# A change to a kernel

A Trainium2 kernel in raw Bass. Each change is traced through the code before it is run; then its result is given, and at the end why.

## The inputs

From the reference program:

~~~python
kernel_name = 'mk_xattn_ffn_d1_seqx_r4_735e3a'
~~~

The reference program's inputs, by name, type and shape:

~~~text
x: float32 [64, 128, 256]
ctx_1024: float32 [64, 128, 256]
mask_Bx1x1xS2_if1: int32 [64, 1, 1, 128]
L0_xattn_Wv: float32 [256, 256]
L0_xattn_bv: float32 [256]
L0_xattn_Wk: float32 [256, 256]
L0_xattn_bk: float32 [256]
L0_xattn_Wq: float32 [256, 256]
L0_xattn_bq: float32 [256]
L0_xattn_Wo: float32 [256, 256]
L0_xattn_bo: float32 [256]
L0_ffn_W1: float32 [256, 1024]
L0_ffn_b1: float32 [1024]
L0_ffn_W2: float32 [1024, 256]
L0_ffn_b2: float32 [256]
~~~

## The kernel

This version passes the check below. Parts that the changes do not touch are left out, as marked.

~~~python
import numpy as np
import concourse.bass as bass
from concourse import mybir
from contextlib import ExitStack
B, S, E, HEADS, F = 64, 128, 256, 16, 1024
D = E // HEADS
P = 128
GB = 2
T = GB * S
GROUPS = B // GB
KT = E // P
FT = F // P
HH = P // D
QUADS = HEADS // 4
EPS = 1e-5
MASKED = float(np.float32(-1e20))
SCORE_SCALE = 1.0 / float(np.sqrt(D))
PAIRS = ((0, 0), (0, 1), (1, 0), (0, 2), (1, 1), (2, 0))
ROWS_PRODUCTS = len(PAIRS) * D
# ... lines 20 to 26 stand in the diff
        self.pair, self.k, self.in_loop = pair, k, in_loop
    def has(self, stage):
        return self.in_loop or 0 <= self.k - LAG[stage] < GROUPS
    def before(self):
        return Step(self.pair, self.k - 1, self.in_loop)
    def parity(self, stage):
        return (self.k - LAG[stage]) % 2
    def group(self, stage):
        return self.pair * 2 + (self.k - LAG[stage])
    def count(self, stage, per, done):
        return self.pair * (2 * per) + (per * (self.k - LAG[stage]) + done)
    def count_alternate(self, stage, per, done):
        return self.pair * per + (per * ((self.k - LAG[stage]) // 2) + done)
def split3(value):
    parts, rest = [], np.float32(value)
    for _ in range(3):
        bits = np.array(rest, np.float32).view(np.uint32).astype(np.uint64)
        bits = ((bits + 0x7FFF + ((bits >> 16) & 1)) & 0xFFFF0000).astype(np.uint32)
        part = bits.view(np.float32)
        parts.append(float(part))
        rest = np.float32(rest - part)
    return parts
def build(nc, x, ctx_t, mask, wq, wk, wv, wo, w1, w2, bq, bk, bv, bo, b1, b2, out):
# ... lines 50 to 52 left out
    out_g = out.rearrange("(g j) p e -> g p j e", j=GB)
    mask_g = mask.rearrange("(g j) a b k -> g (a b) (j k)", j=GB)
    ctx = ExitStack()
    with ctx:
        def sb(name, shape, dt=fp32):
            return ctx.enter_context(nc.sbuf_tensor(name, shape, dt))
        def sem(name):
            return ctx.enter_context(nc.semaphore(name))
# ... lines 61 to 64 left out
        bq_col, bk_col, b1_col = sb("bq_col", [P, KT]), sb("bk_col", [P, KT]), sb("b1_col", [P, FT])
        bv_row, bo_row, b2_row = sb("bv_row", [P, 1, E]), sb("bo_row", [P, 1, E]), sb("b2_row", [P, 1, E])
        ident = sb("ident", [P, P])
        ident_bf = sb("ident_bf", [P, P], bf16)
        minus_half = sb("minus_half", [P, GB])
        x_in = [sb(f"x_in{i}", [P, GB, E]) for i in range(2)]
        n_stats, n_mv = sb("n_stats", [P, GB, 6]), sb("n_mv", [P, GB, 2])
        n_var, n_rstd = sb("n_var", [P, GB]), sb("n_rstd", [P, GB])
        xn = sb("xn", [P, GB, E])
# ... lines 74 to 87 stand in the diff
        probs = sb("probs", [P, HEADS, S])
# ... lines 89 to 95 stand in the diff
        x2T_hi, x2T_lo = sb("x2T_hi", [P, KT, T], f32r), sb("x2T_lo", [P, KT, T], f32r)
        hid = [sb(f"hid{i}", [P, 2, T]) for i in range(2)]
        hid_hi, hid_lo = sb("hid_hi", [P, FT, T], f32r), sb("hid_lo", [P, FT, T], f32r)
        scores = [ctx.enter_context(nc.psum_tensor(f"scores{i}", [P, HEADS // 2, S], fp32)) for i in range(2)]
        attn_ps = ctx.enter_context(nc.psum_tensor("attn_ps", [P, QUADS, S], fp32))
# ... lines 101 to 107 stand in the diff
        n_bn, n_ag, n_var_done, n_pow = sem("n_bn"), sem("n_ag"), sem("n_var_done"), sem("n_pow")
        xn_done, xnT_mm, xnT_hi_done, xnT_lo_done = sem("xn_done"), sem("xnT_mm"), sem("xnT_hi_done"), sem("xnT_lo_done")
        keep_done, mask_parts_done = sem("keep_done"), sem("mask_parts_done")
        ctx_hi_done, ctx_lo_done = sem("ctx_hi_done"), sem("ctx_lo_done")
        q_mm, k_mm, v_mm = sem("q_mm"), sem("k_mm"), sem("v_mm")
        q_out, k_out, q_hi_done, k_hi_done = sem("q_out"), sem("k_out"), sem("q_hi_done"), sem("k_hi_done")
        q_split, k_split, v_done = sem("q_split"), sem("k_split"), sem("v_done")
        q_rows_in, k_rows_in = [sem("q_rows_in0"), sem("q_rows_in1")], [sem("k_rows_in0"), sem("k_rows_in1")]
        scores_mm, max_done, max_split, maxT_mm, max_rows_done = sem("scores_mm"), sem("max_done"), sem("max_split"), sem("maxT_mm"), sem("max_rows_done")
        max_rows_in, shifted_mm, probs_done, attn_mm, attn_out = sem("max_rows_in"), sem("shifted_mm"), sem("probs_done"), sem("attn_mm"), sem("attn_out")
        packed = sem("packed")
        recip_done, attn_norm, attn_split, o_mm = sem("recip_done"), sem("attn_norm"), sem("attn_split"), sem("o_mm")
        res_bias, x2_done, x2_bias_done = sem("res_bias"), sem("x2_done"), sem("x2_bias_done")
        c_bn, c_ag, c_var_done, c_pow = sem("c_bn"), sem("c_ag"), sem("c_var_done"), sem("c_pow")
        x2n_done, x2T_mm, x2T_hi_done, x2T_lo_done = sem("x2n_done"), sem("x2T_mm"), sem("x2T_hi_done"), sem("x2T_lo_done")
        hid_mm, hid_out, hid_hi_done, hid_lo_done = sem("hid_mm"), sem("hid_out"), sem("hid_hi_done"), sem("hid_lo_done")
        f_mm, y_done = sem("f_mm"), sem("y_done")
        act_passed, sp_passed, pool_passed, dve_passed, pe_passed = sem("act_passed"), sem("sp_passed"), sem("pool_passed"), sem("dve_passed"), sem("pe_passed")
        def alone(eng, passed, semaphore, value):
            if isinstance(value, int):
                if value > 0:
                    eng.wait_ge(semaphore, value)
# ... lines 130 to 139 stand in the diff
            here = [(st, f) for f in FILLS[:names.index(name)] if f[2] == me[2] and st.has(f[1])]
            prev, back = st, []
            while not here and not back:
                prev = prev.before()
                if not prev.in_loop and prev.k < 0:
                    return
                back = [(prev, f) for f in FILLS if f[2] == me[2] and prev.has(f[1])]
            at, f = (here or back)[-1]
# ... lines 148 to 160 stand in the diff
        def _(sp):
            def load_group(st):
                group, par = st.group("N"), st.parity("N")
                if st.in_loop or st.k > 1:
# ... lines 165 to 176 left out
            for t, v in ((bq_col, bq), (bk_col, bk), (b1_col, b1)):
                sp.dma_start(t[:, :], v).then_inc(consts_loaded, 16)
            for t, v in ((bv_row, bv), (bo_row, bo), (b2_row, b2)):
                sp.dma_start(t[:, 0, :], v.to_broadcast((P, E))).then_inc(consts_loaded, 16)
            def run_step(st):
# ... lines 182 to 217 stand in the diff
                                     k_parts[:, kp, :, :].rearrange("p a t -> p (a t)")).then_inc(k_rows_in[par], 16)
                if st.has("B"):
# ... lines 220 to 230 stand in the diff
        def _(pool):
            for t in (ident, ident_bf):
                nc.gpsimd.memset(t[:, :], 0.0).then_inc(ident_zeroed, 1)
            pool.wait_ge(ident_zeroed, 2)
            for t in (ident, ident_bf):
                nc.gpsimd.affine_select(out=t[:, :], in_=t[:, :], compare_op=ALU.not_equal, fill=1.0, base=0,
                                        pattern=[[-1, P]], channel_multiplier=1).then_inc(consts_set, 1)
            pair_of_ones = float(np.array([0x3F803F80], np.uint32).view(np.float32)[0])
# ... lines 239 to 249 stand in the diff
                    if st.k == LAG["C"]:
                        pool.wait_ge(consts_loaded, 6 * 16)
# ... lines 252 to 265 stand in the diff
                    alone(pool, pool_passed, attn_norm, st.count("C", 1, 1))
                    alone(pool, pool_passed, o_mm, st.count("C", 1, 0))
                    nc.gpsimd.tensor_scalar(attn_hi[:, :, :], numer[:, :, :], 1.0, 1.0, ALU.mult,
                                            ALU.mult).then_inc(attn_split, 1)
# ... lines 270 to 364 stand in the diff
                    raw = w_raw[:, c0:c0 + w_cols[n]]
                    dve.wait_ge(w_loaded, 6 * 16)
                    nc.vector.tensor_copy(w_hi[n][:, :], raw).then_inc(w_split_hi, 1)
# ... lines 368 to 370 left out
            def run_step(st):
                def statistics(stage, src, stats, mv, var, bn, ag, var_done):
                    for j in range(GB):
                        nc.vector.bn_stats(stats[:, j, :], src[:, j, :]).then_inc(bn, 1)
                    for j in range(GB):
                        alone(dve, dve_passed, bn, st.count(stage, GB, GB))
                        nc.vector.bn_aggr(mv[:, j, :], stats[:, j, :]).then_inc(ag, 1)
                    dve.wait_ge(ag, st.count(stage, GB, GB))
                    nc.vector.tensor_scalar_add(var[:, :], mv[:, :, 1], EPS).then_inc(var_done, 1)
                def normalise(stage, src, mv, rstd, pow_done, dst, done):
                    alone(dve, dve_passed, pow_done, st.count(stage, 1, 1))
                    for j in range(GB):
                        nc.vector.tensor_scalar(dst[:, j, :], src[:, j, :], mv[:, j, 0:1], rstd[:, j:j + 1],
                                                ALU.subtract, ALU.mult).then_inc(done, 1)
                def maxima(j):
# ... lines 386 to 392 left out
                    dve.wait_ge(max_split, st.count("B", 4 * GB, 4 * j + 1))
                    nc.vector.tensor_tensor(max_rest[:, :], minus_max[:, :], max_parts[:, 0, :], ALU.subtract).then_inc(max_split, 1)
                    dve.wait_ge(max_split, st.count("B", 4 * GB, 4 * j + 2))
# ... lines 396 to 473 stand in the diff
                    split_weights(("wo", "w1", "w2"), 3)
            over_steps(dve, run_step)
        @block.tensor
        def _(pe):
            w = {n: (w_hi[n][:, :].rearrange("p (k m) -> p k m", k=KT if n != "w2" else FT),
                     w_lo[n][:, :].rearrange("p (k m) -> p k m", k=KT if n != "w2" else FT)) for n in w_cols}
            def three_passes(out_ap, lhs, rhs, steps, first=True, last=True):
                runs = [(a, b, k) for k in steps for a, b in ((1, 0), (0, 1), (0, 0))]
                for n, (a, b, k) in enumerate(runs):
                    ins = nc.tensor.matmul(out_ap, lhs(a, k), rhs(b, k), start=first and n == 0,
                                           stop=last and n == len(runs) - 1)
                return ins
            def run_step(st):
                def score_rows(j, rows, done, slot_free):
                    par = st.parity("B")
                    for half in range(2):
                        slot_free(half)
                        for i in range(8):
# ... lines 492 to 494 left out
                            a, b = (qs, ks) if rows == ROWS_MASK else (ks, qs)
                            ins = nc.tensor.matmul(scores[half][:, i, :], a, b, start=True, stop=True)
                        ins.then_inc(done, 1)
                def plain_scores(j):
# ... lines 499 to 505 stand in the diff
                        if st.in_loop or st.k > LAG["B"] or j > 0:
                            pe.wait_ge(probs_done, st.count("B", 2 * GB, 2 * j - 1 + half))
                    score_rows(j, ROWS_MASK, scores_mm, slot_free)
                def max_transpose(j):
                    alone(pe, pe_passed, max_split, st.count("B", 4 * GB, 4 * j + 4))
                    alone(pe, pe_passed, attn_out, st.count("B", GB, j))
                    nc.tensor.transpose(max_ps, max_parts[:, :, :].rearrange("p a h -> p (a h)"),
                                        ident_bf[:, :]).then_inc(maxT_mm, 1)
# ... lines 514 to 518 left out
                def attend(j):
                    par = st.parity("B")
                    pe.wait_ge(probs_done, st.count("B", 2 * GB, 2 * j + 2))
                    pe.wait_ge(v_done, st.count("B", 1, 1))
# ... lines 523 to 620 stand in the diff
    import concourse.bacc as bacc
    from concourse.bass_utils import run_bass_kernel_spmd
    n = {k.replace("L0_xattn_", "").replace("L0_ffn_", ""): np.asarray(v) for k, v in inputs.items()}
    def tiles(w):
# ... lines 625 to 631 stand in the diff
        "mask": n["mask_Bx1x1xS2_if1"],
        "wq": tiles(by_dim(n["Wq"])), "wk": tiles(by_dim(n["Wk"])), "wv": tiles(n["Wv"]), "wo": tiles(wo),
        "w1": tiles(n["W1"]), "w2": tiles(n["W2"]),
# ... lines 635 to 645 left out
~~~

## The check

Each version is built for the chip and then run in the instruction-level simulator with its race detector on. The run must end, and the outputs must be finite and agree with the reference within bounds. A version can fail by a data race, a semaphore race, a deadlock, NaN or inf, wrong values, a read of memory that it has not written, or a refusal by the build. The simulator fills memory that was never written with NaN and refuses most reads of bytes that still belong to an earlier tile. The race detector takes semaphore waits and drains, with what follows from them, as order. Queue order serves between TensorE's matmuls and transposes, except in the row-tile case below; on another engine it does not order a compute instruction's write after an earlier compute instruction's read, whatever the distance. It also counts as data races, when nothing orders them, two engines on one PSUM bank and 32-partition quadrant, reads included; two matmuls from different row tiles of one tiling mode into one bank and quadrant; and two Pool instructions in which different Q7 cores both read or both write the same 16 partitions, the cores being counted from each operand's start partition. A wait on an engine's compute instruction covers its earlier compute instructions. Most reads of SBUF or PSUM bytes last written under another tensor's name are refused, padding included.

## Change 1, to the kernel above

~~~diff
--- before.py
+++ after.py
@@ -20,7 +20,7 @@
 ROWS_MASK = ROWS_PRODUCTS + 3
 ROWS_MAX = ROWS_MASK + 3
 def stage_lags():
-    return {"N": 0, "A": 1, "B": 2, "C": 3, "F": 4}
+    return {"N": 0, "A": 1, "B": 2, "C": 3, "G": 4, "F": 5}
 LAG = stage_lags()
 class Step:
     def __init__(self, pair, k, in_loop):
@@ -74,14 +74,14 @@
         ctx_in = [sb(f"ctx_in{i}", [P, KT, T]) for i in range(2)]
         mask_in = [sb(f"mask_in{i}", [P, T], i32) for i in range(2)]
         keep = sb("keep", [P, T])
-        mask_parts = sb("mask_parts", [1, 3, T], bf16)
+        mask_parts, masked_part = sb("mask_parts", [3, T], bf16), sb("masked_part", [3, 1])
         ctx_hi, ctx_lo = sb("ctx_hi", [P, KT, T], f32r), sb("ctx_lo", [P, KT, T], f32r)
         xnT_hi, xnT_lo = sb("xnT_hi", [P, KT, T], f32r), sb("xnT_lo", [P, KT, T], f32r)
         q_rest, k_rest = sb("q_rest", [P, KT, T]), sb("k_rest", [P, KT, T])
         q_parts, k_parts = sb("q_parts", [P, 3, KT, T], bf16), sb("k_parts", [P, 3, KT, T], bf16)
         q_rows = [sb(f"q_rows{i}", [P, HEADS, T], bf16) for i in range(2)]
         k_rows = [sb(f"k_rows{i}", [P, HEADS, T], bf16) for i in range(2)]
-        v_ones = [sb(f"v_ones{i}", [P, GB, HEADS, 2 * D]) for i in range(2)]
+        v_ones = [sb(f"v_ones{i}", [P, GB, HEADS, D, 2]) for i in range(2)]
         minus_max, max_rest = sb("minus_max", [P, HEADS]), sb("max_rest", [P, HEADS])
         max_parts = sb("max_parts", [P, 3, HEADS], bf16)
         max_rows = sb("max_rows", [3 * HEADS, S], bf16)
@@ -89,7 +89,8 @@
         attn_raw = sb("attn_raw", [P, QUADS, T])
         numer, denom = sb("numer", [P, KT, T]), sb("denom", [P, KT, T])
         attn_hi, attn_lo = sb("attn_hi", [P, KT, T], f32r), sb("attn_lo", [P, KT, T], f32r)
-        x_res, x2, x2_bias = sb("x_res", [P, GB, E]), sb("x2", [P, GB, E]), sb("x2_bias", [P, GB, E])
+        x_res, x2 = sb("x_res", [P, GB, E]), sb("x2", [P, GB, E])
+        x2_bias = [sb(f"x2_bias{i}", [P, GB, E]) for i in range(2)]
         c_stats, c_mv = sb("c_stats", [P, GB, 6]), sb("c_mv", [P, GB, 2])
         c_var, c_rstd = sb("c_var", [P, GB]), sb("c_rstd", [P, GB])
         x2n = sb("x2n", [P, GB, E])
@@ -101,7 +102,7 @@
         bank = {n: ctx.enter_context(nc.psum_tensor(f"bank_{n}", [P, 2, T], fp32)) for n in "ABC"}
         max_ps = attn_ps[:, :, :].rearrange("p a b -> p (a b)").bitcast(bf16)[0:3 * HEADS, 0:S]
         w_loaded, consts_loaded, w_split_hi, w_split = sem("w_loaded"), sem("consts_loaded"), sem("w_split_hi"), sem("w_split")
-        ident_zeroed, consts_set = sem("ident_zeroed"), sem("consts_set")
+        ident_zeroed, consts_set, masked_set = sem("ident_zeroed"), sem("consts_set"), sem("masked_set")
         x_loaded, ctx_loaded = [sem("x_loaded0"), sem("x_loaded1")], [sem("ctx_loaded0"), sem("ctx_loaded1")]
         mask_loaded = [sem("mask_loaded0"), sem("mask_loaded1")]
         res_loaded, out_stored = sem("res_loaded"), sem("out_stored")
@@ -130,10 +131,11 @@
             else:
                 eng.wait_ge(semaphore, value)
                 eng.sem_inc(passed, 1)
-        FILLS = [("xnT", "A", "C", xnT_lo_done, 1), ("q", "A", "B", q_out, 1), ("f", "F", "A", y_done, 1),
-                 ("k", "A", "C", k_out, 1), ("o", "C", "B", x2_done, 1), ("v", "A", "C", v_done, 1),
-                 ("x2T", "C", "A", x2T_lo_done, 1), ("h0", "C", "B", hid_out, 4), ("h1", "C", "C", hid_out, 4),
-                 ("h2", "C", "A", hid_out, 4), ("h3", "C", "B", hid_out, 4)]
+        FILLS = [("x2T", "G", "B", x2T_lo_done, 1), ("xnT", "A", "C", xnT_lo_done, 1), ("q", "A", "B", q_out, 1),
+                 ("k", "A", "C", k_out, 1), ("h0", "G", "A", hid_out, 4), ("h1", "G", "B", hid_out, 4),
+                 ("h2", "G", "C", hid_out, 4), ("h3", "G", "A", hid_out, 4), ("v", "A", "B", v_done, 1),
+                 ("o", "C", "C", x2_done, 1), ("f", "G", "A", y_done, 1)]
+        BANK_OF = {name: bank[b] for name, _, b, _, _ in FILLS}
         def bank_free(eng, st, name):
             names = [f[0] for f in FILLS]
             me = FILLS[names.index(name)]
@@ -148,13 +150,13 @@
             done = 1 if f[4] == 1 else int(f[0][1:]) + 1
             eng.wait_ge(f[3], at.count(f[1], f[4], done))
         def over_steps(eng, run_step):
-            full = LAG["F"]
-            for k in range(full):
+            first = LAG["F"] + (GROUPS - LAG["F"]) % 2
+            for k in range(first):
                 run_step(Step(0, k, False))
-            with eng.Fori(0, (GROUPS - full) // 2) as pair:
-                run_step(Step(pair, full, True))
-                run_step(Step(pair, full + 1, True))
-            for k in range(GROUPS, GROUPS + full):
+            with eng.Fori(0, (GROUPS - first) // 2) as pair:
+                run_step(Step(pair, first, True))
+                run_step(Step(pair, first + 1, True))
+            for k in range(GROUPS, GROUPS + LAG["F"]):
                 run_step(Step(0, k, False))
         block = ctx.enter_context(nc.Block())
         @block.sync
@@ -182,36 +184,22 @@
                 if st.has("N") and (st.in_loop or st.k > 0):
                     load_group(st)
                 if st.has("C"):
-                    if st.in_loop or st.k > LAG["C"]:
-                        alone(sp, sp_passed, x2_done, st.count("C", 1, 0))
+                    alone(sp, sp_passed, x2_done, st.count("C", 1, 0))
                     sp.dma_start(x_res[:, :, :], x_g[st.group("C")]).then_inc(res_loaded, 16)
+                if st.has("F"):
+                    alone(sp, sp_passed, y_done, st.count("F", 1, 1))
+                    sp.dma_start(out_g[st.group("F")], x2_bias[st.parity("F")][:, :, :]).then_inc(out_stored, 16)
                 if st.has("A"):
                     par = st.parity("A")
                     if st.in_loop or st.k > LAG["A"] + 1:
                         alone(sp, sp_passed, shifted_mm, st.count("B", 2 * GB, 0))
                     alone(sp, sp_passed, mask_parts_done, st.count("A", 1, 1))
-                    for r in range(3):
-                        sp.dma_start(k_rows[par][ROWS_PRODUCTS + r:ROWS_PRODUCTS + r + 1, :, :],
-                                     mask_parts[0:1, r:r + 1, :].to_broadcast((1, HEADS, T))).then_inc(k_rows_in[par], 16)
-                def max_rows_to_queries(j):
-                    par = st.parity("B")
-                    alone(sp, sp_passed, max_rows_done, st.count("B", GB, j + 1))
-                    sp.dma_start(q_rows[par][ROWS_MASK:ROWS_MAX, :, j * S:(j + 1) * S],
-                                 max_rows[:, :]).then_inc(max_rows_in, 16)
-                if st.has("B"):
-                    max_rows_to_queries(0)
-                if st.has("A"):
-                    par = st.parity("A")
+                    sp.dma_start(k_rows[par][ROWS_PRODUCTS:ROWS_MASK, :, :],
+                                 mask_parts[:, :].unsqueeze(1).to_broadcast((3, HEADS, T))).then_inc(k_rows_in[par], 16)
                     alone(sp, sp_passed, q_split, st.count("A", 3, 3))
                     for n, (qp, _) in enumerate(PAIRS):
                         sp.dma_start(q_rows[par][n * D:(n + 1) * D, :, :].rearrange("d h t -> d (h t)"),
                                      q_parts[:, qp, :, :].rearrange("p a t -> p (a t)")).then_inc(q_rows_in[par], 16)
-                if st.has("B"):
-                    max_rows_to_queries(1)
-                if st.has("F"):
-                    alone(sp, sp_passed, y_done, st.count("F", 1, 1))
-                    sp.dma_start(out_g[st.group("F")], x2_bias[:, :, :]).then_inc(out_stored, 16)
-                if st.has("A"):
                     alone(sp, sp_passed, k_split, st.count("A", 3, 3))
                     for n, (_, kp) in enumerate(PAIRS):
                         sp.dma_start(k_rows[par][n * D:(n + 1) * D, :, :].rearrange("d h t -> d (h t)"),
@@ -220,11 +208,8 @@
                     alone(sp, sp_passed, attn_out, st.count("B", GB, GB))
                     if st.has("C"):
                         alone(sp, sp_passed, attn_split, st.count("C", 2, 2))
-                    for r in range(4):
-                        for half, dst in ((0, numer), (1, denom)):
-                            p0 = 32 * r + D * half
-                            sp.dma_start(dst[64 * (r % 2):64 * (r % 2) + 64, r // 2, :],
-                                         attn_raw[p0:p0 + D, :, :]).then_inc(packed, 16)
+                    for half, dst in ((0, numer), (1, denom)):
+                        sp.dma_start(dst[:, :, :], attn_raw[half::2, :, :]).then_inc(packed, 16)
             over_steps(sp, run_step)
             sp.wait_ge(out_stored, 16 * GROUPS)
         @block.gpsimd
@@ -239,11 +224,18 @@
             fills = [(minus_half[:, :], -0.5)]
             for i in range(2):
                 fills += [(q_rows[i][96:128, :, :].bitcast(fp32), pair_of_ones),
-                          (k_rows[i][96:128, :, :].bitcast(fp32), pair_of_ones), (v_ones[i][:, :, :, :], 1.0)]
+                          (k_rows[i][96:128, :, :].bitcast(fp32), pair_of_ones), (v_ones[i][:, :, :, :, :], 1.0)]
             for done, (dst, value) in enumerate(fills):
                 pool.wait_ge(consts_set, 2 + done)
                 nc.gpsimd.memset(dst, value).then_inc(consts_set, 1)
             pool.wait_ge(consts_set, 9)
+            def split_in_three(st, hi_done, done, parts, rest):
+                alone(pool, pool_passed, hi_done, st.count("A", 1, 1))
+                nc.gpsimd.tensor_tensor(rest[:, :, :], rest[:, :, :], parts[:, 0, :, :], ALU.subtract).then_inc(done, 1)
+                alone(pool, pool_passed, done, st.count("A", 3, 1))
+                nc.gpsimd.tensor_scalar(parts[:, 1, :, :], rest[:, :, :], 1.0, 1.0, ALU.mult, ALU.mult).then_inc(done, 1)
+                alone(pool, pool_passed, done, st.count("A", 3, 2))
+                nc.gpsimd.tensor_tensor(parts[:, 2, :, :], rest[:, :, :], parts[:, 1, :, :], ALU.subtract).then_inc(done, 1)
             def run_step(st):
                 if st.has("C"):
                     alone(pool, pool_passed, res_loaded, st.count("C", 16, 16))
@@ -252,14 +244,8 @@
                     nc.gpsimd.tensor_tensor(x_res[:, :, :], x_res[:, :, :], bo_row[:, :, :].to_broadcast((P, GB, E)),
                                             ALU.add).then_inc(res_bias, 1)
                 if st.has("A"):
-                    par = st.parity("A")
-                    alone(pool, pool_passed, ctx_loaded[par], st.count_alternate("A", 16, 16))
-                    alone(pool, pool_passed, v_mm, st.count("A", 1, 0))
-                    nc.gpsimd.tensor_scalar(ctx_hi[:, :, :], ctx_in[par][:, :, :], 1.0, 1.0, ALU.mult,
-                                            ALU.mult).then_inc(ctx_hi_done, 1)
-                    alone(pool, pool_passed, ctx_hi_done, st.count("A", 1, 1))
-                    nc.gpsimd.tensor_tensor(ctx_lo[:, :, :], ctx_in[par][:, :, :], ctx_hi[:, :, :].bitcast(fp32),
-                                            ALU.subtract).then_inc(ctx_lo_done, 1)
+                    split_in_three(st, q_hi_done, q_split, q_parts, q_rest)
+                    split_in_three(st, k_hi_done, k_split, k_parts, k_rest)
                 if st.has("C"):
                     alone(pool, pool_passed, recip_done, st.count("C", 1, 1))
                     nc.gpsimd.tensor_tensor(numer[:, :, :], numer[:, :, :], denom[:, :, :], ALU.mult).then_inc(attn_norm, 1)
@@ -270,95 +256,111 @@
                     alone(pool, pool_passed, attn_split, st.count("C", 2, 1))
                     nc.gpsimd.tensor_tensor(attn_lo[:, :, :], numer[:, :, :], attn_hi[:, :, :].bitcast(fp32),
                                             ALU.subtract).then_inc(attn_split, 1)
-                if st.has("A"):
-                    for hi_done, done, parts, rest, rows_in in ((q_hi_done, q_split, q_parts, q_rest, q_rows_in),
-                                                                (k_hi_done, k_split, k_parts, k_rest, k_rows_in)):
-                        alone(pool, pool_passed, hi_done, st.count("A", 1, 1))
-                        nc.gpsimd.tensor_tensor(rest[:, :, :], rest[:, :, :], parts[:, 0, :, :],
-                                                ALU.subtract).then_inc(done, 1)
-                        alone(pool, pool_passed, done, st.count("A", 3, 1))
-                        nc.gpsimd.tensor_scalar(parts[:, 1, :, :], rest[:, :, :], 1.0, 1.0, ALU.mult,
-                                                ALU.mult).then_inc(done, 1)
-                        alone(pool, pool_passed, done, st.count("A", 3, 2))
-                        nc.gpsimd.tensor_tensor(parts[:, 2, :, :], rest[:, :, :], parts[:, 1, :, :],
-                                                ALU.subtract).then_inc(done, 1)
+                if st.has("N"):
+                    alone(pool, pool_passed, n_var_done, st.count("N", 1, 1))
+                    nc.gpsimd.tensor_tensor(n_rstd[:, :], n_var[:, :], minus_half[:, :], ALU.pow).then_inc(n_pow, 1)
+                    par = st.parity("N")
+                    alone(pool, pool_passed, ctx_loaded[par], st.count_alternate("N", 16, 16))
+                    alone(pool, pool_passed, v_mm, st.count("N", 1, 0))
+                    nc.gpsimd.tensor_scalar(ctx_hi[:, :, :], ctx_in[par][:, :, :], 1.0, 1.0, ALU.mult,
+                                            ALU.mult).then_inc(ctx_hi_done, 1)
+                    alone(pool, pool_passed, ctx_hi_done, st.count("N", 1, 1))
+                    nc.gpsimd.tensor_tensor(ctx_lo[:, :, :], ctx_in[par][:, :, :], ctx_hi[:, :, :].bitcast(fp32),
+                                            ALU.subtract).then_inc(ctx_lo_done, 1)
                 if st.has("C"):
                     alone(pool, pool_passed, c_var_done, st.count("C", 1, 1))
                     nc.gpsimd.tensor_tensor(c_rstd[:, :], c_var[:, :], minus_half[:, :], ALU.pow).then_inc(c_pow, 1)
-                    if st.in_loop or st.k > LAG["C"]:
-                        alone(pool, pool_passed, out_stored, st.count("C", 16, 0))
-                    nc.gpsimd.tensor_tensor(x2_bias[:, :, :], x2[:, :, :], b2_row[:, :, :].to_broadcast((P, GB, E)),
-                                            ALU.add).then_inc(x2_bias_done, 1)
-                if st.has("N"):
-                    alone(pool, pool_passed, n_var_done, st.count("N", 1, 1))
-                    nc.gpsimd.tensor_tensor(n_rstd[:, :], n_var[:, :], minus_half[:, :], ALU.pow).then_inc(n_pow, 1)
+                    if st.has("F"):
+                        alone(pool, pool_passed, out_stored, st.count("F", 16, 16))
+                    nc.gpsimd.tensor_tensor(x2_bias[st.parity("C")][:, :, :], x2[:, :, :],
+                                            b2_row[:, :, :].to_broadcast((P, GB, E)), ALU.add).then_inc(x2_bias_done, 1)
             over_steps(pool, run_step)
         @block.scalar
         def _(act):
             def run_step(st):
-                def transposed_hi(stage, mm, bank_name, hi, done, used, used_count):
+                def transposed_hi(stage, name, mm, hi, done, used, used_count):
                     alone(act, act_passed, mm, st.count(stage, 1, 1))
                     alone(act, act_passed, used, used_count)
-                    nc.scalar.activation(hi[:, :, :], bank[bank_name][:, :, :], ACT.Copy).then_inc(done, 1)
-                def exps(j):
-                    for half in range(2):
-                        alone(act, act_passed, shifted_mm, st.count("B", 2 * GB, 2 * j + half + 1))
-                        alone(act, act_passed, attn_mm, st.count("B", GB, j))
-                        nc.scalar.activation(probs[:, half * 8:half * 8 + 8, :], scores[half][:, :, :], ACT.Exp,
-                                             scale=SCORE_SCALE).then_inc(probs_done, 1)
+                    nc.scalar.activation(hi[:, :, :], BANK_OF[name][:, :, :], ACT.Copy).then_inc(done, 1)
+                def max_rows_out(j):
+                    alone(act, act_passed, maxT_mm, st.count("B", GB, j + 1))
+                    alone(act, act_passed, max_rows_in, st.count("B", 16 * GB, 16 * j))
+                    nc.scalar.activation(max_rows[:, :], max_ps, ACT.Copy).then_inc(max_rows_done, 1)
+                    alone(act, act_passed, max_rows_done, st.count("B", GB, j + 1))
+                    act.dma_start(q_rows[st.parity("B")][ROWS_MASK:ROWS_MAX, :, j * S:(j + 1) * S],
+                                  max_rows[:, :]).then_inc(max_rows_in, 16)
+                def exps(j, half):
+                    alone(act, act_passed, shifted_mm, st.count("B", 2 * GB, 2 * j + half + 1))
+                    alone(act, act_passed, attn_mm, st.count("B", GB, j))
+                    nc.scalar.activation(probs[:, half * 8:half * 8 + 8, :], scores[half][:, :, :], ACT.Exp,
+                                         scale=SCORE_SCALE).then_inc(probs_done, 1)
                 def attn_evac(j):
                     alone(act, act_passed, attn_mm, st.count("B", GB, j + 1))
                     if j == 0:
-                        alone(act, act_passed, packed, st.count("B", 128, 0))
+                        alone(act, act_passed, packed, st.count("B", 32, 0))
                     nc.scalar.activation(attn_raw[:, :, j * S:(j + 1) * S], attn_ps[:, :, :], ACT.Copy).then_inc(attn_out, 1)
                 def hidden(i):
-                    alone(act, act_passed, hid_mm, st.count("C", 4, i + 1))
-                    alone(act, act_passed, hid_lo_done, st.count("C", 4, i - 1))
+                    alone(act, act_passed, hid_mm, st.count("G", 4, i + 1))
+                    alone(act, act_passed, hid_lo_done, st.count("G", 4, i - 1))
                     for u in range(2):
                         f = 2 * i + u
-                        ins = nc.scalar.activation(hid[i % 2][:, u, :], bank["BCAB"[i]][:, u, :], ACT.Relu,
+                        ins = nc.scalar.activation(hid[i % 2][:, u, :], BANK_OF[f"h{i}"][:, u, :], ACT.Relu,
                                                    bias=b1_col[:, f:f + 1])
                     ins.then_inc(hid_out, 1)
-                    alone(act, act_passed, hid_out, st.count("C", 4, i + 1))
-                    alone(act, act_passed, f_mm, st.count("C", 1, 0))
+                    alone(act, act_passed, hid_out, st.count("G", 4, i + 1))
+                    alone(act, act_passed, f_mm, st.count("G", 1, 0))
                     nc.scalar.activation(hid_hi[:, 2 * i:2 * i + 2, :], hid[i % 2][:, :, :], ACT.Copy).then_inc(hid_hi_done, 1)
-                if st.has("A"):
-                    transposed_hi("A", xnT_mm, "C", xnT_hi, xnT_hi_done, q_mm, st.count("A", 1, 0))
+                def queries_out():
                     if st.k == LAG["A"]:
                         act.wait_ge(consts_loaded, 6 * 16)
                     alone(act, act_passed, q_mm, st.count("A", 1, 1))
                     alone(act, act_passed, q_split, st.count("A", 3, 0))
                     for t in range(KT):
-                        ins = nc.scalar.activation(q_rest[:, t, :], bank["B"][:, t, :], ACT.Identity, bias=bq_col[:, t:t + 1])
+                        ins = nc.scalar.activation(q_rest[:, t, :], BANK_OF["q"][:, t, :], ACT.Identity, bias=bq_col[:, t:t + 1])
                     ins.then_inc(q_out, 1)
                     alone(act, act_passed, q_out, st.count("A", 1, 1))
+                    top_part(q_rest, q_parts, q_rows_in, 96, q_hi_done)
+                def top_part(rest, parts, rows_in, per, done):
                     if st.in_loop or st.k > LAG["A"]:
                         last = st.before()
-                        alone(act, act_passed, q_rows_in[last.parity("A")], last.count_alternate("A", 96, 96))
-                    nc.scalar.activation(q_parts[:, 0, :, :], q_rest[:, :, :], ACT.Copy).then_inc(q_hi_done, 1)
+                        alone(act, act_passed, rows_in[last.parity("A")], last.count_alternate("A", per, per))
+                    nc.scalar.activation(parts[:, 0, :, :], rest[:, :, :], ACT.Copy).then_inc(done, 1)
+                if st.has("G"):
+                    transposed_hi("G", "x2T", x2T_mm, x2T_hi, x2T_hi_done, hid_mm, st.count("G", 4, 0))
+                if st.has("A"):
+                    transposed_hi("A", "xnT", xnT_mm, xnT_hi, xnT_hi_done, q_mm, st.count("A", 1, 0))
+                if st.has("B"):
+                    max_rows_out(0)
+                if st.has("A"):
+                    queries_out()
+                if st.has("B"):
+                    exps(0, 0)
+                if st.has("A"):
                     alone(act, act_passed, k_out, st.count("A", 1, 1))
-                    if st.in_loop or st.k > LAG["A"]:
-                        last = st.before()
-                        alone(act, act_passed, k_rows_in[last.parity("A")], last.count_alternate("A", 144, 144))
-                    nc.scalar.activation(k_parts[:, 0, :, :], k_rest[:, :, :], ACT.Copy).then_inc(k_hi_done, 1)
-                if st.has("B"):
-                    exps(0)
+                    top_part(k_rest, k_parts, k_rows_in, 112, k_hi_done)
+                if st.has("B"):
+                    exps(0, 1)
+                if st.has("G"):
+                    hidden(0)
+                    hidden(1)
+                if st.has("B"):
                     attn_evac(0)
-                if st.has("C"):
-                    transposed_hi("C", x2T_mm, "A", x2T_hi, x2T_hi_done, hid_mm, st.count("C", 4, 0))
-                    hidden(0)
-                if st.has("B"):
-                    exps(1)
-                if st.has("C"):
-                    hidden(1)
-                if st.has("B"):
-                    attn_evac(1)
-                if st.has("C"):
+                if st.has("G"):
                     hidden(2)
                     hidden(3)
+                if st.has("B"):
+                    max_rows_out(1)
+                    exps(1, 0)
+                    exps(1, 1)
+                    attn_evac(1)
             over_steps(act, run_step)
         @block.vector
         def _(dve):
+            for n, r in enumerate((2, 1, 0)):
+                if n:
+                    dve.wait_ge(masked_set, n)
+                nc.vector.memset(masked_part[0:r + 1, :], split3(MASKED)[r]).then_inc(masked_set, 1)
+            dve.wait_ge(masked_set, 3)
             def split_weights(names, n_done):
                 for n in names:
                     c0 = sum(list(w_cols.values())[:list(w_cols).index(n)])
@@ -396,78 +398,85 @@
                     nc.vector.tensor_copy(max_parts[:, 1, :], max_rest[:, :]).then_inc(max_split, 1)
                     dve.wait_ge(max_split, st.count("B", 4 * GB, 4 * j + 3))
                     nc.vector.tensor_tensor(max_parts[:, 2, :], max_rest[:, :], max_parts[:, 1, :], ALU.subtract).then_inc(max_split, 1)
-                    dve.wait_ge(maxT_mm, st.count("B", GB, j + 1))
-                    alone(dve, dve_passed, max_rows_in, st.count("B", 16 * GB, 16 * j))
-                    nc.vector.tensor_copy(max_rows[:, :], max_ps).then_inc(max_rows_done, 1)
-                def transposed_lo(stage, bank_name, hi, lo, hi_done, done):
+                def transposed_lo(stage, name, hi, lo, hi_done, done):
                     alone(dve, dve_passed, hi_done, st.count(stage, 1, 1))
-                    nc.vector.tensor_tensor(lo[:, :, :], bank[bank_name][:, :, :], hi[:, :, :].bitcast(fp32),
+                    nc.vector.tensor_tensor(lo[:, :, :], BANK_OF[name][:, :, :], hi[:, :, :].bitcast(fp32),
                                             ALU.subtract).then_inc(done, 1)
                 def hidden_lo(i):
-                    alone(dve, dve_passed, hid_hi_done, st.count("C", 4, i + 1))
+                    alone(dve, dve_passed, hid_hi_done, st.count("G", 4, i + 1))
                     nc.vector.tensor_tensor(hid_lo[:, 2 * i:2 * i + 2, :], hid[i % 2][:, :, :],
                                             hid_hi[:, 2 * i:2 * i + 2, :].bitcast(fp32), ALU.subtract).then_inc(hid_lo_done, 1)
-                if st.has("A"):
-                    transposed_lo("A", "C", xnT_hi, xnT_lo, xnT_hi_done, xnT_lo_done)
+                def mask_out():
                     par = st.parity("A")
                     alone(dve, dve_passed, mask_loaded[par], st.count_alternate("A", 16, 16))
                     nc.vector.tensor_scalar(keep[:, :], mask_in[par][:, :], 0.0, None, ALU.not_equal).then_inc(keep_done, 1)
                     if st.in_loop or st.k > LAG["A"]:
                         last = st.before()
-                        alone(dve, dve_passed, k_rows_in[last.parity("A")], last.count_alternate("A", 144, 144))
-                    for r, part in enumerate(split3(MASKED)):
-                        ins = nc.vector.tensor_scalar(mask_parts[:, r, :], mask_in[par][0:1, :], 0.0, part,
-                                                      ALU.is_equal, ALU.mult)
-                    ins.then_inc(mask_parts_done, 1)
-                if st.has("B"):
-                    maxima(0)
-                if st.has("A"):
+                        alone(dve, dve_passed, k_rows_in[last.parity("A")], last.count_alternate("A", 112, 112))
+                    nc.vector.tensor_scalar(mask_parts[:, :], mask_in[par][0:3, :], 0.0, masked_part[:, 0:1],
+                                            ALU.is_equal, ALU.mult).then_inc(mask_parts_done, 1)
+                def keys_out():
                     alone(dve, dve_passed, k_mm, st.count("A", 1, 1))
                     alone(dve, dve_passed, keep_done, st.count("A", 1, 1))
                     alone(dve, dve_passed, k_split, st.count("A", 3, 0))
                     if st.k == LAG["A"]:
                         dve.wait_ge(consts_loaded, 6 * 16)
                     for t in range(KT):
-                        ins = nc.vector.scalar_tensor_tensor(out=k_rest[:, t, :], in0=bank["C"][:, t, :],
+                        ins = nc.vector.scalar_tensor_tensor(out=k_rest[:, t, :], in0=BANK_OF["k"][:, t, :],
                                                              scalar=bk_col[:, t:t + 1], in1=keep[:, :],
                                                              op0=ALU.add, op1=ALU.mult)
                     ins.then_inc(k_out, 1)
-                if st.has("C"):
-                    alone(dve, dve_passed, packed, st.count("C", 128, 128))
-                    nc.vector.reciprocal(denom[:, :, :], denom[:, :, :]).then_inc(recip_done, 1)
-                if st.has("A"):
+                def values_out():
                     alone(dve, dve_passed, v_mm, st.count("A", 1, 1))
                     for j in range(GB):
                         ins = nc.vector.tensor_tensor(
-                            v_ones[par][:, j, :, 0:D], bank["C"][:, j, :].rearrange("p (h d) -> p h d", d=D),
+                            v_ones[st.parity("A")][:, j, :, :, 0], BANK_OF["v"][:, j, :].rearrange("p (h d) -> p h d", d=D),
                             bv_row[:, 0, :].rearrange("p (h d) -> p h d", d=D), ALU.add)
                     ins.then_inc(v_done, 1)
+                if st.has("B"):
+                    maxima(0)
+                if st.has("G"):
+                    transposed_lo("G", "x2T", x2T_hi, x2T_lo, x2T_hi_done, x2T_lo_done)
+                if st.has("A"):
+                    transposed_lo("A", "xnT", xnT_hi, xnT_lo, xnT_hi_done, xnT_lo_done)
+                    mask_out()
+                if st.has("F"):
+                    alone(dve, dve_passed, f_mm, st.count("F", 1, 1))
+                    alone(dve, dve_passed, x2_bias_done, st.count("F", 1, 1))
+                    y = x2_bias[st.parity("F")]
+                    nc.vector.tensor_tensor(y[:, :, :], BANK_OF["f"][:, :, :], y[:, :, :], ALU.add).then_inc(y_done, 1)
+                if st.has("N"):
+                    par = st.parity("N")
+                    alone(dve, dve_passed, x_loaded[par], st.count_alternate("N", 16, 16))
+                    statistics("N", x_in[par], n_stats, n_mv, n_var, n_bn, n_ag, n_var_done)
+                if st.has("A"):
+                    keys_out()
+                if st.has("C"):
+                    alone(dve, dve_passed, packed, st.count("C", 32, 32))
+                    nc.vector.reciprocal(denom[:, :, :], denom[:, :, :]).then_inc(recip_done, 1)
+                if st.has("G"):
+                    hidden_lo(0)
+                    hidden_lo(1)
+                if st.has("B"):
+                    maxima(1)
+                if st.has("G"):
+                    hidden_lo(2)
+                    hidden_lo(3)
+                if st.has("A"):
+                    values_out()
                 if st.has("C"):
                     alone(dve, dve_passed, o_mm, st.count("C", 1, 1))
                     alone(dve, dve_passed, res_bias, st.count("C", 1, 1))
                     alone(dve, dve_passed, x2_bias_done, st.count("C", 1, 0))
-                    nc.vector.tensor_tensor(x2[:, :, :], bank["B"][:, :, :], x_res[:, :, :], ALU.add).then_inc(x2_done, 1)
+                    nc.vector.tensor_tensor(x2[:, :, :], BANK_OF["o"][:, :, :], x_res[:, :, :], ALU.add).then_inc(x2_done, 1)
                     alone(dve, dve_passed, x2_done, st.count("C", 1, 1))
                     statistics("C", x2, c_stats, c_mv, c_var, c_bn, c_ag, c_var_done)
-                if st.has("B"):
-                    maxima(1)
+                if st.has("N"):
+                    alone(dve, dve_passed, xnT_mm, st.count("N", 1, 0))
+                    normalise("N", x_in[st.parity("N")], n_mv, n_rstd, n_pow, xn, xn_done)
                 if st.has("C"):
                     alone(dve, dve_passed, x2T_mm, st.count("C", 1, 0))
                     normalise("C", x2, c_mv, c_rstd, c_pow, x2n, x2n_done)
-                if st.has("F"):
-                    alone(dve, dve_passed, f_mm, st.count("F", 1, 1))
-                    alone(dve, dve_passed, x2_bias_done, st.count("F", 1, 1))
-                    nc.vector.tensor_tensor(x2_bias[:, :, :], bank["A"][:, :, :], x2_bias[:, :, :], ALU.add).then_inc(y_done, 1)
-                if st.has("C"):
-                    transposed_lo("C", "A", x2T_hi, x2T_lo, x2T_hi_done, x2T_lo_done)
-                    for i in range(4):
-                        hidden_lo(i)
-                if st.has("N"):
-                    par = st.parity("N")
-                    alone(dve, dve_passed, x_loaded[par], st.count_alternate("N", 16, 16))
-                    statistics("N", x_in[par], n_stats, n_mv, n_var, n_bn, n_ag, n_var_done)
-                    alone(dve, dve_passed, xnT_mm, st.count("N", 1, 0))
-                    normalise("N", x_in[par], n_mv, n_rstd, n_pow, xn, xn_done)
                 if not st.in_loop and st.k == 0:
                     split_weights(("wq", "wk", "wv"), 0)
                 if not st.in_loop and st.k == 1:
@@ -499,7 +508,7 @@
                     if j == 0:
                         par = st.parity("B")
                         pe.wait_ge(q_rows_in[par], st.count_alternate("B", 96, 96))
-                        pe.wait_ge(k_rows_in[par], st.count_alternate("B", 144, 144))
+                        pe.wait_ge(k_rows_in[par], st.count_alternate("B", 112, 112))
                         if st.k == LAG["B"]:
                             pe.wait_ge(consts_set, 9)
                     def slot_free(half):
@@ -523,98 +532,102 @@
                     for quad in range(QUADS):
                         for r in range(4):
                             h = 4 * quad + r
-                            ins = nc.tensor.matmul(attn_ps[32 * r:32 * r + 32, quad, :], v_ones[par][:, j, h, :],
+                            ins = nc.tensor.matmul(attn_ps[32 * r:32 * r + 32, quad, :],
+                                                   v_ones[par][:, j, h, :, :].rearrange("p d a -> p (d a)"),
                                                    probs[:, h, :], start=True, stop=True)
                     ins.then_inc(attn_mm, 1)
-                def transposes(stage, name, bank_name, src, src_done, mm):
+                def transposes(stage, name, src, src_done, mm):
                     bank_free(pe, st, name)
                     pe.wait_ge(src_done, st.count(stage, GB, GB))
                     for t in range(KT):
                         for j in range(GB):
-                            ins = nc.tensor.transpose(bank[bank_name][:, t, j * S:(j + 1) * S],
+                            ins = nc.tensor.transpose(BANK_OF[name][:, t, j * S:(j + 1) * S],
                                                       src[:, j, t * P:(t + 1) * P], ident[:, :])
                     ins.then_inc(mm, 1)
                 def project(name, w_name, hi, lo, mm):
                     bank_free(pe, st, name)
                     for t in range(KT):
-                        ins = three_passes(bank["B" if name == "q" else "C"][:, t, :],
+                        ins = three_passes(BANK_OF[name][:, t, :],
                                            lambda a, k: w[w_name][a][:, k, t * P:(t + 1) * P],
                                            lambda b, k: (hi, lo)[b][:, k, :], range(KT))
                     ins.then_inc(mm, 1)
-                def rows_out(name, bank_name, pair, w_name, mm):
+                def rows_out(name, pair, w_name, mm):
                     bank_free(pe, st, name)
                     for j in range(GB):
-                        ins = three_passes(bank[bank_name][:, j, :],
+                        ins = three_passes(BANK_OF[name][:, j, :],
                                            lambda a, k: pair[a][:, k, j * S:(j + 1) * S],
                                            lambda b, k: w[w_name][b][:, k, :], range(KT))
                     ins.then_inc(mm, 1)
-                def second_product(j, half):
+                def second_product(stage, j, half):
                     steps = range(half * FT // 2, (half + 1) * FT // 2)
-                    if j == 0 and half == 0:
-                        bank_free(pe, st, "f")
-                        pe.wait_ge(hid_lo_done, st.count("F", 4, 4))
-                    ins = three_passes(bank["A"][:, j, :], lambda a, k: (hid_hi, hid_lo)[a][:, k, j * S:(j + 1) * S],
+                    if j == 0:
+                        if half == 0:
+                            bank_free(pe, st, "f")
+                        pe.wait_ge(hid_lo_done, st.count(stage, 4, 2 * half + 2))
+                    ins = three_passes(BANK_OF["f"][:, j, :], lambda a, k: (hid_hi, hid_lo)[a][:, k, j * S:(j + 1) * S],
                                        lambda b, k: w["w2"][b][:, k, :], steps, half == 0, half == 1)
                     if j == GB - 1 and half == 1:
                         ins.then_inc(f_mm, 1)
                 def first_product(i):
                     bank_free(pe, st, f"h{i}")
+                    if i == 0:
+                        pe.wait_ge(x2T_lo_done, st.count("G", 1, 1))
                     for u in range(2):
                         f = 2 * i + u
-                        ins = three_passes(bank["BCAB"[i]][:, u, :], lambda a, k: w["w1"][a][:, k, f * P:(f + 1) * P],
+                        ins = three_passes(BANK_OF[f"h{i}"][:, u, :], lambda a, k: w["w1"][a][:, k, f * P:(f + 1) * P],
                                            lambda b, k: (x2T_hi, x2T_lo)[b][:, k, :], range(KT))
                     ins.then_inc(hid_mm, 1)
-                a, b, c, f = st.has("A"), st.has("B"), st.has("C"), st.has("F")
+                a, b, c, g, f = st.has("A"), st.has("B"), st.has("C"), st.has("G"), st.has("F")
                 if b:
                     plain_scores(0)
+                if f:
+                    second_product("F", 1, 0)
+                if g:
+                    transposes("G", "x2T", x2n, x2n_done, x2T_mm)
                 if a:
                     if st.k == LAG["A"]:
                         pe.wait_ge(w_split, 3)
                         pe.wait_ge(consts_set, 9)
-                    transposes("A", "xnT", "C", xn, xn_done, xnT_mm)
+                    transposes("A", "xnT", xn, xn_done, xnT_mm)
                 if f:
-                    second_product(0, 0)
+                    second_product("F", 1, 1)
+                if b:
+                    max_transpose(0)
                 if a:
                     pe.wait_ge(xnT_lo_done, st.count("A", 1, 1))
                     project("q", "wq", xnT_hi, xnT_lo, q_mm)
-                if b:
-                    max_transpose(0)
-                if f:
-                    second_product(0, 1)
-                if a:
                     pe.wait_ge(ctx_lo_done, st.count("A", 1, 1))
                     project("k", "wk", ctx_hi, ctx_lo, k_mm)
                 if b:
                     shifted_scores(0)
-                if f:
-                    second_product(1, 0)
+                if g:
+                    if st.k == LAG["G"]:
+                        pe.wait_ge(w_split, 6)
+                    first_product(0)
+                    first_product(1)
                 if b:
                     attend(0)
                     plain_scores(1)
+                if g:
+                    first_product(2)
+                    first_product(3)
                 if a:
-                    rows_out("v", "C", (ctx_hi, ctx_lo), "wv", v_mm)
+                    rows_out("v", (ctx_hi, ctx_lo), "wv", v_mm)
+                if b:
+                    max_transpose(1)
                 if c:
                     if st.k == LAG["C"]:
                         pe.wait_ge(w_split, 6)
                     pe.wait_ge(attn_split, st.count("C", 2, 2))
-                    rows_out("o", "B", (attn_hi, attn_lo), "wo", o_mm)
-                if b:
-                    max_transpose(1)
-                if f:
-                    second_product(1, 1)
-                if c:
-                    transposes("C", "x2T", "A", x2n, x2n_done, x2T_mm)
-                    pe.wait_ge(x2T_lo_done, st.count("C", 1, 1))
-                    first_product(0)
+                    rows_out("o", (attn_hi, attn_lo), "wo", o_mm)
+                if g:
+                    second_product("G", 0, 0)
                 if b:
                     shifted_scores(1)
-                if c:
-                    first_product(1)
-                    first_product(2)
+                if g:
+                    second_product("G", 0, 1)
                 if b:
                     attend(1)
-                if c:
-                    first_product(3)
             over_steps(pe, run_step)
 _INS = ["x", "ctx_t", "mask", "wq", "wk", "wv", "wo", "w1", "w2", "bq", "bk", "bv", "bo", "b1", "b2"]
 def kernel(**inputs):
@@ -625,7 +638,7 @@
         return w.reshape(w.shape[0] // P, P, w.shape[1]).transpose(1, 0, 2).reshape(P, -1)
     def by_dim(w):
         return w.reshape(w.shape[0], HH, KT, D).transpose(0, 2, 3, 1).reshape(w.shape[0], E)
-    wo = n["Wo"].reshape(QUADS, KT, 2, D, E).transpose(1, 2, 3, 0, 4).reshape(E, E)
+    wo = n["Wo"].reshape(2, KT, 4, D, E).transpose(1, 2, 3, 0, 4).reshape(E, E)
     arrays = {
         "x": n["x"],
         "ctx_t": n["ctx_1024"].reshape(GROUPS, GB, S, KT, P).transpose(0, 4, 3, 1, 2).reshape(GROUPS, P, KT, T),
~~~

### Trace

1. Hunks in order.
- Lags: G=4 is new, F=5.
- `mask_parts` becomes [3,T] and `masked_part` [3,1] is new. `v_ones` becomes [..,D,2]. `x2_bias` becomes two slots.
- Semaphore `masked_set` is new. `FILLS` is reordered with new banks, and `BANK_OF` is new.
- `over_steps`: first = 5 + 27%2 = 6.
- SP: x_res load, output store, one mask DMA, six q and six k DMAs, two pack DMAs (`packed` 32 per group).
- Pool: `split_in_three` moves ahead of the `attn_norm` and `attn_split` work, and the ctx split moves to stage N.
- ACT: takes over `max_rows` and its DMA; hidden moves to G.
- DVE: `masked_part` memsets, `mask_out`, `keys_out`, `values_out`, new order. The `maxT_mm` wait at `j + 1` and the `max_rows_in` wait leave `maxima`.
- PE: new order, with the second product split over two steps. Host: `wo` is permuted.

2. Loop counts. GROUPS=32. Steps 0..5 are unrolled, 13 pairs cover 6..31, and 32..36 are the tail. At k=6, stage F is group 1 and `count("F",1,1)` is 2 at pair 0. `count_alternate("N",16,16)` at k=6 is 16*3+16=64, the fourth load of slot 0. Step 5, seen as `prev` from step 6, has every stage. The counts agree.

3. Is the head layout still right? The stationary columns are (d a), so PSUM partition 32r+2d+a holds v for a=0 and the sum for a=1. `attn_raw[half::2]` has 64 rows, s=16r+d, of 4x256 elements. The destination has 128 rows of 2x256, so 4s+quad = 2p+kt. That gives p=32r+2d+quad//2 and kt=quad%2. `reshape(2,KT,4,D,E).transpose(1,2,3,0,4)` gives row kt*128+32r+2d+quad//2. They match. Both sides hold 65,536 elements. The stride is in dim 0 of a DMA source; the one-row rule in the Trainium skill's SBUF page concerns compute engines.

4. Mask parts. The memsets cover rows 0:3, 0:2 and 0:1 with parts 2, 1 and 0, the second and third each after `wait_ge(masked_set, n)`, so row r ends with part r. `dve.wait_ge(masked_set, 3)` precedes the read. `mask_in` rows 0..2 are alike, since `keep` needs the mask on all rows. Immediate 0.0 plus a [3,1] fp32 pointer is a legal scalar pair. The DMA fills k rows 96..98, and the total is (1+6)*16=112, the value used by all three waiters.

5. Removed waits: DVE no longer waits for `maxT_mm` at `j + 1` at the end of `maxima`. Does PE finish reading? The next `maxima` needs the next plain scores, which PE issues after the transpose (`max_transpose(0)` before `plain_scores(1)`, `max_transpose(1)` before the next step's `plain_scores(0)`). A wait on PE's increment covers earlier PE work. The head of `maxima` is left out, but the scores it reduces come from that increment.
`max_rows` is rewritten only after `max_rows_in` at 16j, and its DMA waits for `max_rows_done`. `attend` overwrites `max_ps` after exps, which follow shifted scores that consume that DMA.

6. Banks. PE's order is x2T(B), xnT(C), q(B), k(C), h0(A), h1(B), h2(C), h3(A), v(B), o(C), f(A), exactly the `FILLS` order. At k=6, h0 waits for `y_done` at prev.count("G",1,1)=2, which is this step's F (group 1). h3 waits for `hid_out` of h0, f for that of h3, v for h1, and o for h2. The next x2T waits for v and the next xnT for o. With A gone (k=33), h1 falls back to x2T in the same step. Each reader pair (ACT hi, then DVE lo) is ordered by hi_done, and the refill waits for lo. Banks: scores 4, attn 1, A/B/C 3, total 8.

7. Accumulation in bank A. j=0 runs both halves in step k, and j=1 starts in step k+1. The j=1 start clears the bits of the whole bank after j=0 is complete, and only bits; the j=0 data stays. `hid_hi` for the next group waits for `f_mm` at count("G",1,0), which at k=6 is 2, reached by this step's F. `hid_lo` follows through `hid_hi_done`. Half 0 uses blocks i=0,1 and waits for 2; half 1 waits for 4.

8. `x2_bias` slots. At k=6, C is group 3 and F is group 1, both slot 1. Pool waits for `out_stored` at 32, which SP issues this step after `y_done`. At k=3 and 4 the slots are fresh. Closed by `if st.has("F")`.

9. Same-engine write after read on DVE. The `x2`, `c_mv` reads in the last normalise reach DVE back through `x2n_done`, PE x2T, ACT and `x2T_hi_done`, waited earlier in this step. `n_mv` goes the same way through `xnT_hi_done`. For `keep`, ACT waited for `k_out` before this step's `xnT_hi_done`. `c_rstd` on Pool follows `c_var_done`, which carries that chain.

10. Ctx split at N. At step k Pool waits for `v_mm` at k, given by this step's v of group k-1, so `ctx_hi` is free. PE's k waits for `ctx_lo_done` count("A",1,1), produced one step earlier. The load's own slot waits are left out.
`v_ones`: `values_out` waits for this step's `v_mm`, which covers the attend of the previous step on the same slot. Ones come from Pool before `consts_set` 9, waited by PE ahead of xnT.

11. Is there a cycle in a full step?
- PE `maxT0` needs `maxima(0)` and the previous step's `attn_out`. ACT then does max rows, q, exps(0,0) (PE shifted0 needs the ctx of the previous step), k, exps(0,1), hidden 0 and 1.
- hidden(2) needs hidden_lo(0), which follows recip, fed by the previous step's packing. hidden_lo(2) follows `maxima(1)`, and `plain_scores(1)` is issued before h2.
- v needs `hid_out` 2. Pool reaches `attn_split` after q and k splits and recip, before it waits for `v_mm`, and o comes after v.
- `n_pow` precedes the ctx split; `c_pow` needs DVE's x2 statistics, which precede both normalises. SP stores before the A waits, and y needs the F products and an `x2_bias_done` of an earlier step.
No wait points forward.

12. Row buffers. At k=6 SP waits for `shifted_mm` at 16, all shifts of groups 0..3; group 5 reuses group 3's slot. The max DMA on the ACT queue writes rows 99..101, disjoint from rows 0..98 in the plain product. Packing waits for `attn_out` and `attn_split`; `attn_raw` is rewritten after `packed` count("B",32,0).

13. Space. `x2_bias` adds 2,048 B and `mask_parts` drops from 1,536 to 512 B, so growth is about 1 KiB. Visible tensors plus 72 KiB for the weights come to about 202 KiB of 208. The weight declarations are left out, so that total is approximate.

14. No fault was found. The riskiest access is DVE's rewrite of `max_parts` without the `maxT_mm` wait at `j + 1`, closed by the PE order of `max_transpose` before the next `plain_scores`. Left over are the strided, unequal-shape pack DMA and the unseen load waits. The forecast is a pass.

Verdict before the run: it passes the check (chance of passing: 82 in 100).

### Result

The version failed with a semaphore race.

~~~text
SemaphoreRace: SP (I-402) increments semaphore 114:out_stored from 464 to 480 and is not ordered after Pool (I-758)'s wait for it >= 464, which can be met by SP (I-394) (incremented it to 464) and also by this update: on hardware the wait may pass after either.
~~~

## Trying a fix

Pool's wait for `out_stored` >= 464 is that of k=33, `st.count("F", 16, 16)` = 16*29, meant for group 28's store. SP's update to 480 is group 29's store at k=34. SP waits there only for `x2_done` and `y_done`. Their chain needs `c_pow` of k=33, and Pool issues that instruction before its `out_stored` wait, so nothing puts the second store behind that wait or the first store's completion. The moved wait beside the two-slot `x2_bias` set this off; step 8 checked the count and slot, not the next increment. At k=35 the store to 496 has the same gap against Pool's wait for 480. One repair is to order each store after Pool's previous wait: the previous `x2_bias_done` follows it, and SP can take it directly before the store.

~~~diff
--- before.py
+++ after.py
@@ -188,4 +188,6 @@
                     sp.dma_start(x_res[:, :, :], x_g[st.group("C")]).then_inc(res_loaded, 16)
                 if st.has("F"):
+                    if st.before().has("C"):
+                        alone(sp, sp_passed, x2_bias_done, st.count("C", 1, 0))
                     alone(sp, sp_passed, y_done, st.count("F", 1, 1))
                     sp.dma_start(out_g[st.group("F")], x2_bias[st.parity("F")][:, :, :]).then_inc(out_stored, 16)
~~~

At k=34 SP waits for `x2_bias_done` 31, which Pool gives after its wait for 464; at k=35 it waits for 32. The guard drops the wait at k=36, where 33 would never come. Pool's previous step needs only SP work already issued, so no cycle appears. Later `x2_bias_done` increments follow the counted ones on Pool. No memory is added. The left-out loads and a second race hidden in the tail remain the risk; a pass is likely. Chance of passing: 85 in 100.

The patched version passed the check.

The run confirms that the wait on `x2_bias_done` before each store up to k=35 closes this race; it was not run on a chip. The fault is cured: Pool gives that increment only after its `out_stored` wait. The given-up overlap is between a store and Pool's previous refill of the other slot. The SP transfers queued behind the store in a full step wait too. No run tested change 1's other hunks alone.

## Why change 1 failed

A further increment, beyond those that a wait counts, that could meet the wait in place of one of them must be ordered after that wait or after the increments it counted. Here the added dependency supplies the first of these, since SP issues the next store only after Pool has passed its wait.

A chip was exposed too in the failing version. The Trainium skill's DMA page says early engine completions of a later DMA can fill the count of an earlier one sharing its semaphore. Pool could then overwrite slot 0 during its store. Formerly, with one `x2_bias`, every next store needed the add behind Pool's wait.

The trace in hindsight. Step 8 went wrong. It found that Pool "waits for `out_stored` at 32, which SP issues this step after `y_done`" and closed with `if st.has("F")`. That shows that the value is reached and the slots match. It never asked what holds back the next increment.

Carrying its own k=6 one step on would have raised the question. Group 2's store at k=7 takes `out_stored` from 32 to 48 and needs `x2_bias_done` = 3, given by Pool at k=5, before the wait. In a full step PE also waits for row DMAs that SP issued after the earlier store, which may be why no earlier step was reported. SP issues no row DMAs once stage A has ended, so the tail had to be traced on its own.

Step 11 checked that no wait points forward, which rules out a cycle but not an early increment. Step 14 then named the `max_parts` rewrite as the riskiest access, though `out_stored`, shared by two buffers, was riskier. The slot numbers and the value 32 in step 8 recount correctly.

To carry over. When a single buffer becomes two slots, check each DMA completion semaphore it used: where a wait counts the earlier DMA and not the next that increments it, the next must be ordered after that wait or after that earlier DMA's full completion. Giving each slot its own semaphore is another way, if each slot's next DMA is ordered in the same way.
